# Opening of the attention phase on the Scalar engine: early activation-table warm-up and a new order of the first exponentials and the max copies

A Trainium2 kernel in raw Bass, reviewed for correctness before it was run.

## The reference

~~~python
import numpy as np
import jax
import jax.numpy as jnp
def _softmax(x, axis=-1):
    return jax.nn.softmax(x, axis=axis)
def _gelu(x):
    return jax.nn.gelu(x, approximate=True)
def _silu(x):
    return jax.nn.silu(x)
def _sigmoid(x):
    return jax.nn.sigmoid(x)
def _layernorm(x, axis=-1, eps=1e-05):
    m = jnp.mean(x, axis=axis, keepdims=True)
    v = jnp.var(x, axis=axis, keepdims=True)
    return (x - m) / jnp.sqrt(v + eps)
def _scatter_add(tgt, idx, src, axis=0):
    return tgt.at[idx].add(src)
def _segment_sum(src, seg, n):
    return jax.ops.segment_sum(src, seg, n)
kernel_name = 'mk_macaron_d2_jaxref_r8_87f0fd'
def setup_inputs(seed: int=0):
    np.random.seed(seed)
    _w = jnp.asarray
    def _L0_attn_setup():
        import jax, jax.numpy as jnp
        import numpy as np
        import math
        D_MODEL = 128
        N_HEADS = 16
        HEAD_DIM = D_MODEL // N_HEADS
        BAND_RADIUS = 2
        BAND_VAL = 0.1
        def _band_mask(S, dtype):
            i = jnp.arange(S)
            band = (jnp.abs(i[:, None] - i[None, :]) <= BAND_RADIUS).astype(dtype) * BAND_VAL
            return band[None, None, :, :]
        key = jax.random.key(seed)
        ks = jax.random.split(key, 12)
        B, S = (4, 256)
        scale = 1.0 / math.sqrt(D_MODEL)
        inp = {'x': jax.random.normal(ks[0], (B, S, D_MODEL), dtype=jnp.float32), 'ocr_context': jax.random.normal(ks[1], (B, S, D_MODEL), dtype=jnp.float32), 'Wq': jax.random.normal(ks[2], (D_MODEL, D_MODEL), dtype=jnp.float32) * scale, 'bq': jnp.zeros((D_MODEL,), dtype=jnp.float32), 'Wk': jax.random.normal(ks[3], (D_MODEL, D_MODEL), dtype=jnp.float32) * scale, 'bk': jnp.zeros((D_MODEL,), dtype=jnp.float32), 'Wv': jax.random.normal(ks[4], (D_MODEL, D_MODEL), dtype=jnp.float32) * scale, 'bv': jnp.zeros((D_MODEL,), dtype=jnp.float32), 'Wo': jax.random.normal(ks[5], (D_MODEL, D_MODEL), dtype=jnp.float32) * scale, 'bo': jnp.zeros((D_MODEL,), dtype=jnp.float32), 'ocr_bias': jax.random.normal(ks[6], (D_MODEL,), dtype=jnp.float32)}
        return inp
    _L0_attn_in = _L0_attn_setup()
    def _L0_ffn_setup():
        import jax, jax.numpy as jnp
        import numpy as np
        D_MODEL = 128
        M = 64
        INNER = 16
        key = jax.random.key(seed)
        ks = jax.random.split(key, 9)
        def init(k, shape, fan_in):
            bound = 1.0 / np.sqrt(fan_in)
            return jax.random.uniform(k, shape, jnp.float32, -bound, bound)
        x = jax.random.normal(ks[0], (16, 512, D_MODEL), dtype=jnp.float32)
        Win = init(ks[1], (D_MODEL, M), D_MODEL)
        bin_ = init(ks[2], (M,), D_MODEL)
        W1 = init(ks[3], (M, INNER), 1)
        b1 = init(ks[4], (M, INNER), 1)
        W2 = init(ks[5], (M, INNER), INNER)
        b2 = init(ks[6], (M,), INNER)
        Wout = init(ks[7], (M, D_MODEL), M)
        bout = init(ks[8], (D_MODEL,), M)
        return {'x': x, 'Win': Win, 'bin_': bin_, 'W1': W1, 'b1': b1, 'W2': W2, 'b2': b2, 'Wout': Wout, 'bout': bout}
    _L0_ffn_in = _L0_ffn_setup()
    def _L1_attn_setup():
        import jax, jax.numpy as jnp
        import numpy as np
        from math import sqrt
        N_HEAD = 16
        W_SCALE = 0.02
        def _reference_tuple_inner(x, W_dq, W_uq, W_dkv, W_uk, W_uv, W_o):
            B, T, C = x.shape
            nh = N_HEAD
            hs = C // nh
            n_kvl = W_dkv.shape[0]
            k_eff = (W_dq.T @ W_uq.T @ W_uk).reshape(nh, hs, n_kvl)
            v_eff = jnp.transpose((W_uv.T @ W_o.T).reshape(n_kvl, nh, hs), (1, 0, 2))
            c_kv = x @ W_dkv.T
            q = x @ W_dq.T @ W_uq.T
            q = q.reshape(B, T, nh, hs)
            q_lat = jnp.einsum('bqhd,hdl->bhql', q, k_eff)
            attn = jnp.einsum('bhql,bkl->bhqk', q_lat, c_kv) / sqrt(hs)
            causal = jnp.tril(jnp.ones((T, T), dtype=bool))
            attn = jnp.where(causal[None, None], attn, -jnp.inf)
            attn = jax.nn.softmax(attn, axis=-1)
            y_lat = jnp.einsum('bhqk,bkl->bhql', attn, c_kv)
            y = jnp.einsum('bhql,hld->bqhd', y_lat, v_eff).reshape(B, T, C)
            return (y, c_kv)
        key = jax.random.key(seed)
        ks = jax.random.split(key, 7)
        B, T, C = (2, 256, 128)
        QL, KVL = (64, 64)
        return {'x': jax.random.normal(ks[0], (B, T, C), dtype=jnp.float32), 'W_dq': jax.random.normal(ks[1], (QL, C), dtype=jnp.float32) * W_SCALE, 'W_uq': jax.random.normal(ks[2], (C, QL), dtype=jnp.float32) * W_SCALE, 'W_dkv': jax.random.normal(ks[3], (KVL, C), dtype=jnp.float32) * W_SCALE, 'W_uk': jax.random.normal(ks[4], (C, KVL), dtype=jnp.float32) * W_SCALE, 'W_uv': jax.random.normal(ks[5], (C, KVL), dtype=jnp.float32) * W_SCALE, 'W_o': jax.random.normal(ks[6], (C, C), dtype=jnp.float32) * W_SCALE}
    _L1_attn_in = _L1_attn_setup()
    def _L1_ffn_setup():
        import jax, jax.numpy as jnp
        import numpy as np
        BLOCK = 16
        _GRID = jnp.array([0.0, 0.5, 1.0, 1.5, 2.0, 3.0, 4.0, 6.0], dtype=jnp.float32)
        _MID = jnp.array([0.25, 0.75, 1.25, 1.75, 2.5, 3.5, 5.0], dtype=jnp.float32)
        def fp4_quant_dequant(x):
            shape = x.shape
            xb = x.reshape(shape[:-1] + (shape[-1] // BLOCK, BLOCK))
            scale = jnp.max(jnp.abs(xb), axis=-1, keepdims=True) / 6.0
            scale = jnp.maximum(scale, jnp.float32(1e-12))
            xn = xb / scale
            idx = jnp.searchsorted(_MID, jnp.abs(xn))
            q = _GRID[idx] * jnp.sign(xn) * scale
            return q.reshape(shape)
        def fp4_linear(x, w):
            xq = fp4_quant_dequant(x)
            wq = fp4_quant_dequant(w)
            return jnp.einsum('bsk,nk->bsn', xq, wq)
        key = jax.random.key(seed)
        k1, k2, k3, k4 = jax.random.split(key, 4)
        H, I = (128, 352)
        x = jax.random.normal(k1, (4, 512, H), dtype=jnp.float32)
        w_gate = jax.random.normal(k2, (I, H), dtype=jnp.float32) * 0.02
        w_up = jax.random.normal(k3, (I, H), dtype=jnp.float32) * 0.02
        w_down = jax.random.normal(k4, (H, I), dtype=jnp.float32) * 0.02
        return {'x': x, 'w_gate': w_gate, 'w_up': w_up, 'w_down': w_down}
    _L1_ffn_in = _L1_ffn_setup()
    _d = {'L0_attn_x': _L0_attn_in['x'], 'L0_attn_ocr_context': _L0_attn_in['ocr_context'], 'L0_attn_Wq': _L0_attn_in['Wq'], 'L0_attn_bq': _L0_attn_in['bq'], 'L0_attn_Wk': _L0_attn_in['Wk'], 'L0_attn_bk': _L0_attn_in['bk'], 'L0_attn_Wv': _L0_attn_in['Wv'], 'L0_attn_bv': _L0_attn_in['bv'], 'L0_attn_Wo': _L0_attn_in['Wo'], 'L0_attn_bo': _L0_attn_in['bo'], 'L0_attn_ocr_bias': _L0_attn_in['ocr_bias'], 'L0_ffn_Win': _L0_ffn_in['Win'], 'L0_ffn_bin_': _L0_ffn_in['bin_'], 'L0_ffn_W1': _L0_ffn_in['W1'], 'L0_ffn_b1': _L0_ffn_in['b1'], 'L0_ffn_W2': _L0_ffn_in['W2'], 'L0_ffn_b2': _L0_ffn_in['b2'], 'L0_ffn_Wout': _L0_ffn_in['Wout'], 'L0_ffn_bout': _L0_ffn_in['bout'], 'L1_attn_W_dq': _L1_attn_in['W_dq'], 'L1_attn_W_uq': _L1_attn_in['W_uq'], 'L1_attn_W_dkv': _L1_attn_in['W_dkv'], 'L1_attn_W_uk': _L1_attn_in['W_uk'], 'L1_attn_W_uv': _L1_attn_in['W_uv'], 'L1_attn_W_o': _L1_attn_in['W_o'], 'L1_ffn_w_gate': _L1_ffn_in['w_gate'], 'L1_ffn_w_up': _L1_ffn_in['w_up'], 'L1_ffn_w_down': _L1_ffn_in['w_down']}
    _x0 = _d['L0_attn_x']
    _d['L0_attn_x'] = jax.random.normal(jax.random.fold_in(jax.random.key(seed), 1), (8, 256, 128), dtype=_x0.dtype)
    del _x0
    return _d
def reference(L0_attn_x, L0_attn_ocr_context, L0_attn_Wq, L0_attn_bq, L0_attn_Wk, L0_attn_bk, L0_attn_Wv, L0_attn_bv, L0_attn_Wo, L0_attn_bo, L0_attn_ocr_bias, L0_ffn_Win, L0_ffn_bin_, L0_ffn_W1, L0_ffn_b1, L0_ffn_W2, L0_ffn_b2, L0_ffn_Wout, L0_ffn_bout, L1_attn_W_dq, L1_attn_W_uq, L1_attn_W_dkv, L1_attn_W_uk, L1_attn_W_uv, L1_attn_W_o, L1_ffn_w_gate, L1_ffn_w_up, L1_ffn_w_down):
    def _L0_attn_ref(x, ocr_context, Wq, bq, Wk, bk, Wv, bv, Wo, bo, ocr_bias):
        import jax, jax.numpy as jnp
        import numpy as np
        import math
        D_MODEL = 128
        N_HEADS = 16
        HEAD_DIM = D_MODEL // N_HEADS
        BAND_RADIUS = 2
        BAND_VAL = 0.1
        def _band_mask(S, dtype):
            i = jnp.arange(S)
            band = (jnp.abs(i[:, None] - i[None, :]) <= BAND_RADIUS).astype(dtype) * BAND_VAL
            return band[None, None, :, :]
        B, S, _ = x.shape
        q = x @ Wq.T + bq + ocr_bias
        k = x @ Wk.T + bk
        v = x @ Wv.T + bv
        q = q.reshape(B, S, N_HEADS, HEAD_DIM).transpose(0, 2, 1, 3)
        k = k.reshape(B, S, N_HEADS, HEAD_DIM).transpose(0, 2, 1, 3)
        v = v.reshape(B, S, N_HEADS, HEAD_DIM).transpose(0, 2, 1, 3)
        scores = jnp.einsum('bhsd,bhtd->bhst', q, k) / math.sqrt(HEAD_DIM)
        scores = scores + _band_mask(S, scores.dtype)
        attn = jax.nn.softmax(scores, axis=-1)
        out = jnp.einsum('bhst,bhtd->bhsd', attn, v)
        out = out.transpose(0, 2, 1, 3).reshape(B, S, D_MODEL)
        return out @ Wo.T + bo
    def _L0_ffn_ref(x, Win, bin_, W1, b1, W2, b2, Wout, bout):
        import jax, jax.numpy as jnp
        import numpy as np
        D_MODEL = 128
        M = 64
        INNER = 16
        s = jnp.einsum('btd,dm->btm', x, Win) + bin_
        h = jax.nn.relu(s[..., None] * W1 + b1)
        g = jnp.einsum('btmh,mh->btm', h, W2) + b2
        out = jnp.einsum('btm,md->btd', g, Wout) + bout
        return out
    def _L1_attn_ref(x, W_dq, W_uq, W_dkv, W_uk, W_uv, W_o):
        import jax, jax.numpy as jnp
        import numpy as np
        from math import sqrt
        N_HEAD = 16
        W_SCALE = 0.02
        def _reference_tuple_inner(x, W_dq, W_uq, W_dkv, W_uk, W_uv, W_o):
            B, T, C = x.shape
            nh = N_HEAD
            hs = C // nh
            n_kvl = W_dkv.shape[0]
            k_eff = (W_dq.T @ W_uq.T @ W_uk).reshape(nh, hs, n_kvl)
            v_eff = jnp.transpose((W_uv.T @ W_o.T).reshape(n_kvl, nh, hs), (1, 0, 2))
            c_kv = x @ W_dkv.T
            q = x @ W_dq.T @ W_uq.T
            q = q.reshape(B, T, nh, hs)
            q_lat = jnp.einsum('bqhd,hdl->bhql', q, k_eff)
            attn = jnp.einsum('bhql,bkl->bhqk', q_lat, c_kv) / sqrt(hs)
            causal = jnp.tril(jnp.ones((T, T), dtype=bool))
            attn = jnp.where(causal[None, None], attn, -jnp.inf)
            attn = jax.nn.softmax(attn, axis=-1)
            y_lat = jnp.einsum('bhqk,bkl->bhql', attn, c_kv)
            y = jnp.einsum('bhql,hld->bqhd', y_lat, v_eff).reshape(B, T, C)
            return (y, c_kv)
        return _reference_tuple_inner(x, W_dq, W_uq, W_dkv, W_uk, W_uv, W_o)[0]
    def _L1_ffn_ref(x, w_gate, w_up, w_down):
        import jax, jax.numpy as jnp
        import numpy as np
        BLOCK = 16
        _GRID = jnp.array([0.0, 0.5, 1.0, 1.5, 2.0, 3.0, 4.0, 6.0], dtype=jnp.float32)
        _MID = jnp.array([0.25, 0.75, 1.25, 1.75, 2.5, 3.5, 5.0], dtype=jnp.float32)
        def fp4_quant_dequant(x):
            shape = x.shape
            xb = x.reshape(shape[:-1] + (shape[-1] // BLOCK, BLOCK))
            scale = jnp.max(jnp.abs(xb), axis=-1, keepdims=True) / 6.0
            scale = jnp.maximum(scale, jnp.float32(1e-12))
            xn = xb / scale
            idx = jnp.searchsorted(_MID, jnp.abs(xn))
            q = _GRID[idx] * jnp.sign(xn) * scale
            return q.reshape(shape)
        def fp4_linear(x, w):
            xq = fp4_quant_dequant(x)
            wq = fp4_quant_dequant(w)
            return jnp.einsum('bsk,nk->bsn', xq, wq)
        gate = fp4_linear(x, w_gate)
        y = fp4_linear(x, w_up)
        h = jax.nn.silu(gate) * y
        return fp4_linear(h, w_down)
    x = L0_attn_x
    x = x + 0.5 * _L0_ffn_ref(_layernorm(x, axis=-1), L0_ffn_Win, L0_ffn_bin_, L0_ffn_W1, L0_ffn_b1, L0_ffn_W2, L0_ffn_b2, L0_ffn_Wout, L0_ffn_bout)
    x = x + _L0_attn_ref(_layernorm(x, axis=-1), L0_attn_ocr_context, L0_attn_Wq, L0_attn_bq, L0_attn_Wk, L0_attn_bk, L0_attn_Wv, L0_attn_bv, L0_attn_Wo, L0_attn_bo, L0_attn_ocr_bias)
    x = x + 0.5 * _L0_ffn_ref(_layernorm(x, axis=-1), L0_ffn_Win, L0_ffn_bin_, L0_ffn_W1, L0_ffn_b1, L0_ffn_W2, L0_ffn_b2, L0_ffn_Wout, L0_ffn_bout)
    x = x + 0.5 * _L1_ffn_ref(_layernorm(x, axis=-1), L1_ffn_w_gate, L1_ffn_w_up, L1_ffn_w_down)
    x = x + _L1_attn_ref(_layernorm(x, axis=-1), L1_attn_W_dq, L1_attn_W_uq, L1_attn_W_dkv, L1_attn_W_uk, L1_attn_W_uv, L1_attn_W_o)
    x = x + 0.5 * _L1_ffn_ref(_layernorm(x, axis=-1), L1_ffn_w_gate, L1_ffn_w_up, L1_ffn_w_down)
    return x
_drawn_inputs = setup_inputs
def setup_inputs(seed=0):
    import zlib
    import numpy as np
    out = dict(_drawn_inputs(seed))
    spreads = {'L0_attn_bq': (0.0, 0.585),
     'L0_attn_bk': (0.0, 0.8),
     'L0_attn_bv': (0.0, 0.1),
     'L0_attn_bo': (0.0, 0.1)}
    factors = {'L0_ffn_bin_': 8.0,
     'L1_attn_W_dq': 8.0,
     'L1_attn_W_uq': 8.0,
     'L1_attn_W_dkv': 8.0,
     'L1_attn_W_uk': 8.0,
     'L1_attn_W_uv': 8.0,
     'L1_attn_W_o': 8.0,
     'L1_ffn_w_gate': 5.845,
     'L1_ffn_w_up': 5.617,
     'L1_ffn_w_down': 5.64}
    for name, (base, spread) in spreads.items():
        noise = np.random.default_rng([zlib.crc32(name.encode()), seed]).standard_normal(out[name].shape)
        drawn = base * np.exp(spread * noise) if base else spread * noise
        out[name] = jnp.asarray(drawn.astype(out[name].dtype))
    for name, factor in factors.items():
        out[name] = (out[name] * factor).astype(out[name].dtype)
    return out
~~~

## The kernel before

This version passed the check below.

Parts that the change does not touch are left out, as marked.

~~~python
import math
import numpy as np
from functools import partial
import concourse.bass as bass
from concourse import mybir
from contextlib import ExitStack
B, S, D = 8, 256, 128
P = 128
H, HD = 16, 8
NT = B * S // P
M, INNER = 64, 16
KVL, QL = 64, 64
FI = 352
BLK = 16
NPART = 3
NCYC = 2 * NPART - 1
NQK = NPART * NPART * HD
NST = NQK + NPART
EPS = 1e-5
BAND = 2
BAND_UNIT = 10.0
BAND_GAIN = math.exp(0.1)
QSCALE = BAND_UNIT / HD ** 0.5
HH = H // 2
NPAIR = INNER // 2
HA = 5
ND = INNER - 2 * HA
NEG = -1e30
ROUND = 1.5 * 2.0 ** 22
EXP_BITS = 0x7F800000
TIE_DOWN = 1.0 - 2.0 ** -22
SIX = 6.0 * (1.0 - 2.0 ** -22)
SQ_SCALE = (0.185 * 2.0 ** 22) ** 0.5
SQ_BIAS = 149.0 * 2.0 ** 15
BPAD = BLK + 1
NBX, NBH = 2 * D // BLK, 2 * FI // BLK
PACKED = [("bin2", 1), ("w1", NPAIR), ("b1", NPAIR), ("w2", NPAIR), ("b2", 1), ("win", 2 * M), ("wout", D), ("bout", D),
# ... lines 38 to 41 left out
PK_FFN = sum(w for _, w in PACKED[:10])
def build(nc, A, out_d):
    f32, bf16, i32 = mybir.dt.float32, mybir.dt.bfloat16, mybir.dt.int32
    ALU, ACT, AX = mybir.AluOpType, mybir.ActivationFunctionType, mybir.AxisListType
    ctx = ExitStack()
    sems = {}
    def sem(name):
        if name not in sems:
            sems[name] = ctx.enter_context(nc.semaphore(name))
        return sems[name]
    with ctx:
        def sb(name, shape, dt=f32):
            return ctx.enter_context(nc.sbuf_tensor(name, shape, dt))
        psum = ctx.enter_context(nc.psum_tensor("psum", [P, 8, 512], f32))
# ... lines 56 to 111 left out
        q_dram = nc.dram_tensor("q_dram", (2, B, NPART, HD, H, S), bf16).ap()
        k_dram = nc.dram_tensor("k_dram", (2, B, NCYC, HD, H, S), bf16).ap()
# ... lines 114 to 138 left out
        fx_q = [sb(f"fx_q{i}", [P, 2 * D]) for i in range(4)]
        sq_bias = sb("sq_bias", [P, 1])
        table = sb("table", [P, 1])
        eps_t = sb("eps_t", [P, 2])
        band_f = xbuf["v"][:, 0:P + 2 * BAND]
# ... lines 144 to 218 left out
        NEARLY = 2
# ... lines 220 to 363 left out
        NSAVE = 16 * 3
        def proj_phase(inst, nu0, tu0, x_ready, entry, q_ready, k_ready, between):
# ... lines 366 to 386 left out
            def act_first(act, u, par, which, tag):
                act.wait_ge(sem(f"p_{tag}ps"), u + 1)
                if not l0:
                    for el in range(2):
                        act.wait_ge(sem(f"p_dram{u % 4}{el}"), NSAVE)
# ... lines 392 to 438 left out
            def act_body(act, k, par, there):
                if there(0):
                    xT_act(act, k + (tu0 - p0), par, "p_vps", k - 1, bx)
                second = k - 1 == p0 and not l0
                if there(1):
                    act_second(act, k - 1, 1 - par, 0, "q")
                if second:
                    act_second(act, k - 1, 1 - par, 1, "k")
                if there(1) and not l0:
                    act_v(act, k - 1)
                if there(0):
                    act_first(act, k, par, 0, "q")
                if there(1) and not second:
                    act_second(act, k - 1, 1 - par, 1, "k")
                if there(0):
# ... lines 454 to 462 left out
            def dve_body(dve, k, par, there):
                if there(1) and not there(0) and l0:
                    dve_v(dve, k - 1)
                if there(0):
# ... lines 467 to 497 left out
        PR = HH // 2
        HEAD = [2 * (t % 4) + t // 4 for t in range(HH)]
        def value_rows(t):
            return t[:].rearrange("p k (n g) (x r) -> p (k n) (g x) r", g=2, x=2)
        MASKED = (3, 4)
        GR = HH // 4
        NSTACK = 16 * 2 * NPART
        NROW = 16
        def attn_phase(inst):
# ... lines 507 to 629 left out
            def pool_mask(pool, qd, slot, p):
# ... lines 631 to 633 left out
                if l0:
# ... lines 635 to 637 left out
                    ins = nc.gpsimd.tensor_tensor(wide, wide, bandw[:].unsqueeze(1).unsqueeze(1).to_broadcast([P, 2, 2, P]), ALU.mult)
                if not l0:
                    nc.gpsimd.tensor_tensor(gate[:, PR * slot + p:PR * slot + p + 1], mhalf[:, 0:1], mhalf[:, 0:1], ALU.add)
                    diag = pexp[p].rearrange("p e (t c) -> p e t c", t=2)[:, :, :, 0:P]
# ... lines 642 to 644 left out
            def dve_mask(dve, p):
# ... lines 646 to 649 left out
                nc.vector.tensor_tensor(wide, wide, bandw[:].unsqueeze(1).unsqueeze(1).to_broadcast([P, 2, 2, P]),
                                        ALU.mult).then_inc(sem("a_mskd"), 1)
            def act_maxT(act, qd, slot):
                act.wait_ge(sem("a_nT"), 4 * qd + (slot + 1))
                wait(act, f"a_row{(slot - 2) % 4}", NROW * (qd + (1 if slot >= 2 else 0)))
                nc.scalar.activation(nmT[slot % 2][:], bank[3][0:NPART * HH * 2, 0:P], ACT.Copy).then_inc(sem("a_nTc"), 1)
            def act_ou(act, qd, slot):
                act.wait_ge(sem("a_pv"), GR * 4 * qd + GR * (slot + 1))
                wait(act, "a_ouT", 4 * qd + (slot - 1))
                nc.scalar.activation(ou[slot % 2][:].rearrange("p t q -> p (t q)"), bank[2][:, 0:S], ACT.Copy).then_inc(sem("a_ou"), 1)
            def act_oT(act, qd, bpar):
                act.wait_ge(sem("a_oT"), 2 * qd + (bpar + 1))
                wait(act, "a_yps", 2 * qd + bpar)
                nc.scalar.activation(oT[:].rearrange("d t q -> d (t q)"), bank[3][:, 0:2 * P], ACT.Copy).then_inc(sem("a_oTc"), 1)
            def dve_max(dve, qd, slot, p):
                if p == 0:
                    wait(dve, "a_n2", 4 * qd + (slot - 1))
                for e in range(2):
                    h = 2 * p + e
                    dve.wait_ge(sem("a_s"), HH * 4 * qd + (HH * slot + h + 1))
                    if l0:
                        nc.vector.tensor_reduce(nm[slot % 2][:, HEAD[h]], bank[e].rearrange("p (t k) -> p t k", t=2), AX.X, ALU.max,
                                                negate=True).then_inc(sem("a_max"), 1)
                    else:
                        nc.vector.tensor_reduce(nm3[slot % 2][:, HEAD[h]], bank[e][:, 0:3 * P].rearrange("p (t k) -> p t k", t=3), AX.X, ALU.max,
                                                negate=True).then_inc(sem("a_max"), 1)
            def dve_causal(dve, qd, slot):
                dve.wait_ge(sem("a_max"), HH * 4 * qd + HH * (slot + 1))
                n = nm3[slot % 2]
                nc.vector.tensor_tensor(n[:, :, 1], n[:, :, 1], n[:, :, 2], ALU.min).then_inc(sem("a_nm"), 1)
            def pool_split(pool, qd, slot):
                u = 4 * qd + slot
                if l0:
                    pool.wait_ge(sem("a_max"), HH * 4 * qd + HH * (slot + 1))
                else:
                    pool.wait_ge(sem("a_nm"), u - (4 * q0 - 1))
                g, m = nc.gpsimd, nm[slot % 2][:] if l0 else nm3[slot % 2][:, :, 0:2]
                b, r, z = nmb[slot % 2], nmr[:].rearrange("p (h t) -> p h t", t=2), zero[:].rearrange("p (h t) -> p h t", t=2)
                hi, mid, lo = (b[:, i].rearrange("p (h t) -> p h t", t=2) for i in range(NPART))
                wait(pool, "a_nT", u - 1)
                g.tensor_tensor(hi, m, z, ALU.add).then_inc(sem("a_n1"), 1)
                pool.wait_ge(sem("a_n1"), u + 1)
                g.tensor_tensor(r, m, hi, ALU.subtract).then_inc(sem("a_n2"), 1)
                pool.wait_ge(sem("a_n2"), u + 1)
                g.tensor_tensor(mid, r, z, ALU.add).then_inc(sem("a_n3"), 1)
                pool.wait_ge(sem("a_n3"), u + 1)
                g.tensor_tensor(lo, r, mid, ALU.subtract).then_inc(sem("a_n4"), 1)
            def dve_norm(dve, qd, slot):
                u = 4 * qd + slot
                dve.wait_ge(sem("a_ouT"), 4 * qd + (slot + 1))
                wait(dve, "a_o", u)
                ps = bank[3][:, 0:2 * P].rearrange("p (t h r) -> p t h r", t=2, h=HH)
                nc.vector.reciprocal(rsum[:], ps[:, :, :, HD:HD + 1]).then_inc(sem("a_rs"), 1)
                dve.wait_ge(sem("a_rs"), u + 1)
                if slot % 2 == 0:
                    if l0:
                        wait(dve, "a_oT", 2 * qd + slot // 2 - 1)
                    else:
                        wait(dve, "a_x", 2 * (qd - q0) + slot // 2 - 1)
                nc.vector.tensor_tensor(o_sb[slot // 2][:, :, heads(slot):heads(slot) + HH], ps[:, :, :, 0:HD],
                                        rsum[:].to_broadcast([P, 2, HH, HD]), ALU.mult).then_inc(sem("a_o"), 1)
            def dve_y(dve, qd, bpar):
                dve.wait_ge(sem("a_yps"), 2 * qd + (bpar + 1))
                xs = tiles(4 * (qd - q0) + 2 * bpar, 2)
                nc.vector.tensor_tensor(xs, bank[3][:, 0:2 * P].rearrange("p (t d) -> p t d", t=2), xs, ALU.add).then_inc(sem("a_y"), 1)
            def pool_x(pool, qd, bpar):
                pool.wait_ge(sem("a_o"), 4 * qd + (2 * bpar + 2))
                xs = tiles(4 * (qd - q0) + 2 * bpar, 2)
                nc.gpsimd.tensor_tensor(xs, xs, o_sb[bpar][:].rearrange("p t h d -> p t (h d)"), ALU.add).then_inc(sem("a_x"), 1)
            def neighbour(qd, slot, by):
                return (qd + (slot + by) // 4, (slot + by) % 4)
            def unit(eng, which, qd, slot, has_prev, has_prev2, has_1, has_2, has_3, extra=lambda point: None):
                extra("begin")
                prev, prev2, n1, n2, n3 = (neighbour(qd, slot, k) for k in (-1, -2, 1, 2, 3))
                done = has_prev and slot % 2 == 0
                late = l0 and has_prev2 and slot % 2 == 1
                db, yb = (prev[0], prev[1] // 2), (prev2[0], prev2[1] // 2)
                if which == "sp":
                    if has_3 and has_prev:
                        sp_stack(eng, *n3)
                    if has_1 and has_prev:
                        sp_rows(eng, *n1)
                final_band = l0 and not has_1
                if which == "pool" and not final_band:
                    pool_mask(eng, qd, slot, 0)
                    pool_mask(eng, qd, slot, 1)
                    extra("mask1")
                    if has_2 and slot % 2 == 0:
                        pool_vb(eng, n2[0], n2[1] // 2)
                    pool_mask(eng, qd, slot, 2)
                    pool_mask(eng, qd, slot, 3)
                    extra("mask3")
                    if has_2:
                        pool_split(eng, *n2)
                    if done and not l0:
                        pool_x(eng, *db)
                if which == "pe":
                    opening = int(not has_prev)
                    if has_2:
                        pe_scores(eng, *n2, 0, opening, 2)
                    if has_prev:
                        pe_shifted(eng, qd, slot, 0)
                    if late:
                        pe_y(eng, *yb)
                    if has_prev:
                        pe_shifted(eng, qd, slot, 1)
                    extra("shifted1")
                    if has_2:
                        pe_scores(eng, *n2, 1, opening, 2)
                    if has_prev:
                        pe_values(eng, *prev, 1)
                    if has_2:
                        pe_scores(eng, *n2, 2, opening, 2)
                    if has_1 and has_prev:
                        pe_maxT(eng, *n1)
                    pe_shifted(eng, qd, slot, 2)
                    pe_idle(eng, opening, 2)
                    pe_shifted(eng, qd, slot, 3)
                    if has_prev:
                        if has_1:
                            eng.wait_ge(sem("a_nTc"), 4 * n1[0] + (n1[1] + 1))
                        pe_ouT(eng, *prev)
                    if has_2:
                        pe_scores(eng, *n2, 3, opening, 2)
                    pe_values(eng, qd, slot, 0)
                    if done and l0:
                        pe_oT(eng, *db)
                if which == "act":
                    if has_prev:
                        act_exp(eng, qd, slot, 0)
                        act_exp(eng, qd, slot, 1)
                    if has_1 and not has_2 and not l0:
                        act_maxT(eng, *n1)
                    if has_prev:
                        act_ou(eng, *prev)
                    if has_1 and has_prev and (has_2 or l0):
                        act_maxT(eng, *n1)
                    extra("maxT")
                    act_exp(eng, qd, slot, 2)
                    act_exp(eng, qd, slot, 3)
                    if done and l0:
                        act_oT(eng, *db)
                if which == "dve":
                    if has_2:
                        dve_max(eng, *n2, 0)
                    if late:
                        dve_y(eng, *yb)
                    if has_2:
                        dve_max(eng, *n2, 1)
                    extra("max1")
                    if has_2:
                        dve_max(eng, *n2, 2)
                    if final_band:
                        dve_mask(eng, 0)
                        dve_mask(eng, 1)
                    if has_prev:
                        dve_norm(eng, *prev)
                    if final_band:
                        dve_mask(eng, 2)
                    if has_2:
                        dve_max(eng, *n2, 3)
                        if not l0:
                            dve_causal(eng, *n2)
                extra("end")
            def saved(sp, c, els=range(2)):
                for e in els:
                    sp.wait_ge(sem(f"p_dram{c}{e}"), NSAVE * (inst + 1))
            def prefetch(eng, which):
                if which == "sp":
                    eng.wait_ge(sem("c_const"), 16 * 3)
                    saved(eng, 0, [0])
                    sp_stack(eng, q0, 0)
                    sp_stack(eng, q0, 1)
                    saved(eng, 0, [1])
                    sp_stack(eng, q0, 2)
            def front(eng, which, slot):
                if l0 and slot == 0 and which in ("pe", "pool"):
                    eng.wait_ge(sem("c_masks"), 1)
                if l0 and slot == 0 and which == "pe":
                    eng.wait_ge(sem("c_ba"), 6)
                if slot == 0:
                    if which == "pool" or which == "pe" and l0:
                        eng.wait_ge(sem("p_v"), 4 * inst + 4)
                if slot == 1 and which == "pe":
                    if not l0:
                        eng.wait_ge(sem("p_v"), 4 * inst + 4)
                    for tag in "qk":
                        eng.wait_ge(sem(f"p_{tag}r"), 4 * inst + 4)
                if which == "pe":
                    for p in range(PR):
                        pe_scores(eng, q0, slot, p, 1)
                        if slot == 1 and p == 1:
                            pe_maxT(eng, q0, 0)
                    if slot == 1:
                        pe_shifted(eng, q0, 0, 0)
                        pe_shifted(eng, q0, 0, 1)
                        pe_maxT(eng, q0, 1)
                if which == "dve":
                    for p in range(PR):
                        dve_max(eng, q0, slot, p)
                    if not l0:
                        dve_causal(eng, q0, slot)
                if which == "sp":
                    sp_rows(eng, q0, slot)
                    if slot == 0:
                        sp_stack(eng, q0, 3)
                if which == "act":
                    if slot == 1:
                        act_exp(eng, q0, 0, 0)
                        act_exp(eng, q0, 0, 1)
                    act_maxT(eng, q0, slot)
                if which == "pool":
                    if slot == 0:
                        pool_vb(eng, q0, 0)
                    pool_split(eng, q0, slot)
            def quad(eng, which, n, beside, loop=lambda qd, slot, point: None, final=lambda slot, point: None):
                if which == "sp" and n < 2:
                    for c in ((1,), (2, 3))[n]:
                        saved(eng, c)
                if n == 0:
                    for slot in range(4):
                        unit(eng, which, q0, slot, slot > 0, slot > 1, True, True, True)
                elif n == 1:
                    if l0:
                        with eng.Fori(q0 + 1, q0 + 3) as i:
                            for slot in range(4):
                                unit(eng, which, i, slot, True, True, True, True, True)
                    else:
                        for i in range(q0 + 1, q0 + 3):
                            for slot in range(4):
                                unit(eng, which, i, slot, True, True, True, True, True, partial(loop, i, slot))
                else:
                    for slot in range(4):
                        beside(slot)
                        unit(eng, which, q0 + 3, slot, True, True, slot < 3, slot < 2, slot < 1, partial(final, slot))
            def back(eng, which, ffn=None):
                if which == "pe":
                    if ffn:
                        ffn["lead"](eng, which, "xT")
                    pe_values(eng, *last_slot, 1)
                    if ffn:
                        ffn["lead"](eng, which, "s")
                    pe_ouT(eng, *last_slot)
                if which == "act":
                    if ffn:
                        ffn["lead"](eng, which, "xT")
                    act_ou(eng, *last_slot)
                    if ffn:
                        ffn["lead"](eng, which, "s")
                if which == "dve":
                    dve_norm(eng, *last_slot)
                if l0:
                    if which == "pe":
                        pe_oT(eng, q0 + 3, 1)
                        pe_y(eng, q0 + 3, 1)
                    if which == "act":
                        act_oT(eng, q0 + 3, 1)
                        if ffn:
                            ffn["lead"](eng, which, "h")
                    if which == "dve":
                        if ffn:
                            ffn["lead"](eng, which, "next")
                        dve_y(eng, q0 + 3, 1)
                elif which == "pool":
                    pool_x(eng, q0 + 3, 1)
            return dict(prefetch=prefetch, front=front, quad=quad, back=back)
        STEPS = 8
        def quant_step(dve, n, src, width, bf, tag, count, par):
            nb = width // BLK
            def blocks(t):
                return t.rearrange("p (b k) -> p b k", k=BLK)
            am, sc, rr, rs = (bf[k][:, 0:nb] for k in ("am", f"sc{par}", "rr", "rs"))
            v, p, t = (bf[k][:, 0:width] for k in "vpt")
            if n == 1:
                wait(dve, f"{tag}s", count - 2)
            if n > 0:
                dve.wait_ge(sem(f"{tag}{n - 1}"), count)
            if n == 0:
                ins = nc.vector.tensor_reduce(am, blocks(src), AX.X, ALU.max, apply_absolute_value=True)
            elif n == 1:
                ins = nc.vector.tensor_scalar(sc, am, 1.0 / 6.0, 1e-12, ALU.mult, ALU.max)
            elif n == 2:
                ins = nc.vector.reciprocal(rr, sc)
            elif n == 3:
                ins = nc.vector.tensor_scalar(rs, rr, TIE_DOWN, None, ALU.mult)
            elif n == 4:
                return
            elif n == 5:
                ins = nc.vector.tensor_scalar(p.bitcast(i32), v.bitcast(i32), EXP_BITS, None, ALU.bitwise_and)
            elif n == 6:
                ins = nc.vector.tensor_scalar(p, p, 1.0, ROUND, ALU.max, ALU.mult)
            else:
                ins = nc.vector.tensor_tensor(t, p, v, ALU.add)
            ins.then_inc(sem(f"{tag}{n}"), 1)
        def quant_v_pool(pool, src, width, bf, tag, count):
            nb = width // BLK
            pool.wait_ge(sem(f"{tag}3"), count)
            nc.gpsimd.tensor_tensor(bf["v"][:, 0:width].rearrange("p (b k) -> p b k", k=BLK), src.rearrange("p (b k) -> p b k", k=BLK),
                                    bf["rs"][:, 0:nb].unsqueeze(2).to_broadcast([P, nb, BLK]), ALU.mult).then_inc(sem(f"{tag}4"), 1)
        def quant_pool(pool, dst, width, bf, tag, count, par, readers):
            nb = width // BLK
            p, t = (bf[k][:, 0:width] for k in "pt")
            pool.wait_ge(sem(f"{tag}7"), count)
            nc.gpsimd.tensor_tensor(t, t, p, ALU.subtract).then_inc(sem(f"{tag}8"), 1)
            pool.wait_ge(sem(f"{tag}8"), count)
            for name, v in readers:
                wait(pool, name, v)
            nc.gpsimd.tensor_tensor(dst.rearrange("p (b k) -> p b k", k=BLK), t.rearrange("p (b k) -> p b k", k=BLK),
                                    bf[f"sc{par}"][:, 0:nb].unsqueeze(2).to_broadcast([P, nb, BLK]), ALU.mult).then_inc(sem(f"{tag}s"), 1)
        KB = (P, P, FI - 2 * P)
        def fp4_phase(inst, nu0, x_ready, entry):
            d0 = 8 * inst
            def blocks(t):
                return t.rearrange("p (b k) -> p b k", k=BLK)
            def spread(t, nb):
                return t.unsqueeze(2).to_broadcast([P, nb, BLK])
            def halves(t):
                return t[:].rearrange("p (t n) -> p t n", t=2)
            late = inst == 1
            GB, UB, TB, OB = (0, 4, 3, 2) if late else (1, 3, 5, 0)
            GROUPED = 6 if late else 0
            def turn(u):
                r = u - d0
                return d0 + (r // 2 if r < GROUPED else r - GROUPED // 2)
            def norm(u):
                r = u - d0
                nu = nu0 + (turn(u) - d0 if late else r // 2)
                return nu, nu % 2, 0 if late else 2 * (r % 2)
            def pad(u, par):
                return xpad[u - d0] if late else xpad[par]
            def x_am(u, par):
                return xam_q[:, (u - d0) * NBX:(u - d0 + 1) * NBX] if late else xbuf[f"am{par}"][:]
            def x_rr(u):
                return xrr_q[:, 0:NBX] if late else xbuf["rr"][:]
            def x_rs(u):
                return xrs_q[:, (u - d0) * NBX:(u - d0 + 1) * NBX] if late else xbuf["rs"][:]
            def xq(u, par):
                return fx_q[(u - d0) % 4] if late else fx_q[par]
            ROUNDED = 3 if late else 0
            def stepped(u):
                return u - d0 >= ROUNDED
            def alone(u):
                return u - d0 >= GROUPED
            hq_flat = [hq[i][:].rearrange("p t n -> p (t n)") for i in range(2)]
            tile_blocks = NBX // 2
            def pe_x_transpose(pe, u, par):
                pe.wait_ge(sem("xo"), u + 1)
                wait(pe, "d_sg", u)
                for t in range(2):
                    last = nc.tensor.transpose(bank[GB + t][:, FI:FI + P], xq(u, par)[:, t * D:(t + 1) * D], ident[:])
                last.then_inc(sem("d_xTps"), 1)
            def pe_gate(pe, u, par):
                pe.wait_ge(sem("d_xT"), u + 1)
                for t in range(2):
                    last = nc.tensor.matmul(bank[GB + t][:, 0:FI], fxT[par][:, t * P:(t + 1) * P], wgT[:], start=True, stop=True)
                last.then_inc(sem("d_gps"), 1)
            def pe_up(pe, u, par):
                wait(pe, "d_h", u)
                for t in range(2):
                    last = nc.tensor.matmul(bank[UB + t][:, 0:FI], fxT[par][:, t * P:(t + 1) * P], wuT[:], start=True, stop=True)
                last.then_inc(sem("d_ups"), 1)
            def pe_o_transpose(pe, u, par):
                pe.wait_ge(sem("ho"), u + 1)
                for c in range(3):
                    if c == 2:
                        pe.wait_ge(sem("d_x"), u + 1)
                    for t in range(2):
                        out = bank[(TB, TB, OB)[c]][0:KB[c], (c % 2) * 2 * P + t * P:(c % 2) * 2 * P + (t + 1) * P]
                        last = nc.tensor.transpose(out, hq[par][:, t, c * P:c * P + KB[c]], ident[:])
                last.then_inc(sem("d_hTps"), 1)
            def pe_o(pe, u, par):
                pe.wait_ge(sem("d_hT"), u + 1)
                for t in range(2):
                    for c in range(3):
                        last = nc.tensor.matmul(bank[OB][:, (2 + t) * P:(3 + t) * P], hT[par][0:KB[c], c, t * P:(t + 1) * P], wdT[0:KB[c], c],
                                                start=(c == 0), stop=(c == 2))
                last.then_inc(sem("d_ops"), 1)
            def act_center(act, u, par):
                nu, lp, o = norm(u)
                act.wait_ge(sem("ln_mv"), nu + 1)
                if not late:
                    wait(act, "xv", u - 1)
                for t in range(2):
                    last = nc.scalar.activation(pad(u, par)[:, t * tile_blocks:(t + 1) * tile_blocks, 0:BLK], blocks(x[:, 2 * (u - d0) + t]),
                                                ACT.Identity, bias=mv[lp][:, o + t, 0:1], scale=-1.0)
                last.then_inc(sem("xcen"), 1)
            def act_scale(act, u, par):
                nu, lp, o = norm(u)
                act.wait_ge(sem("ln_rstd"), nu + 1)
                act.wait_ge(sem("xcen"), turn(u) + 1)
                for t in range(2):
                    xs = pad(u, par)[:, t * tile_blocks:(t + 1) * tile_blocks, 0:BLK]
                    last = nc.scalar.activation(xs, xs, ACT.Copy, scale=rstd[lp][:, o + t:o + t + 1])
                if late or o == 2:
                    last.then_inc(sem("ln_xn"), 1)
                else:
                    last.then_inc(sem("xhalf"), 1)
            def act_x_magic(act, u):
                act.wait_ge(sem("xv"), u + 1)
                wait(act, "xM", u)
                nc.scalar.activation(xbuf["S"][:], xbuf["v"][:], ACT.Square, scale=SQ_SCALE).then_inc(sem("xS"), 1)
                act.wait_ge(sem("xS"), u + 1)
                wait(act, "xq", u)
                nc.scalar.activation(xbuf["M"][:], xbuf["S"][:], ACT.Identity, bias=sq_bias[:, 0:1]).then_inc(sem("xM"), 1)
            def act_x_six(act, u):
                act.wait_ge(sem("xrr"), turn(u) + 1)
                if not late:
                    wait(act, "xv", u)
                nc.scalar.activation(x_rs(u), x_rr(u), ACT.Copy, scale=SIX).then_inc(sem("xrs"), 1)
            def act_h_square(act, u, par):
                act.wait_ge(sem("hv"), u + 1)
# ... lines 1061 to 1075 left out
            def dve_stats(dve, u, par):
                nu, lp, o = norm(u)
                if not late:
                    if o == 0:
                        ln_stats(dve, nu, lp, 2 * (u - d0), 4, x_ready(u - d0))
# ... lines 1081 to 1091 left out
            def pool_rstd(pool, u, par):
                nu, lp, o = norm(u)
                if not late:
                    if o == 0:
                        ln_pool(pool, nu, lp, 4)
# ... lines 1097 to 1233 left out
            def dve_x_scales(dve, u, par):
# ... lines 1235 to 1238 left out
                else:
                    dve.wait_ge(sem("xhalf"), (u - d0) // 2 + 1)
                if not late:
                    wait(dve, "xo", u - 1)
                nc.vector.tensor_reduce(x_am(u, par), pad(u, par)[:], AX.X, ALU.max, apply_absolute_value=True).then_inc(sem("xam"), 1)
# ... lines 1244 to 1323 left out
            def pe_body(pe, k, par, there):
                if there(5) and (k - 5 > d0 or not late):
                    pe_up(pe, k - 5, 1 - par)
                if there(4):
# ... lines 1328 to 1365 left out
            def filling(eng, which, part):
# ... lines 1367 to 1372 left out
                if at == ("act", "first"):
                    nc.scalar.activation(table[:], sq_bias[:], ACT.Silu)
                if at == ("act", "norms"):
                    act_center(eng, d0, 0)
# ... lines 1377 to 1389 left out
        NW = 3
# ... lines 1391 to 1678 left out
        NLOAD = 16 * (2 + 4)
        @block.gpsimd
        def _(pool):
# ... lines 1682 to 1696 left out
            g.memset(eps_t[:], EPS)
            g.memset(sq_bias[:], SQ_BIAS)
            g.memset(hh[:, :, BLK:], 6e-12)
            pool.wait_ge(sem("c_z"), 2)
# ... lines 1701 to 1743 left out
def kernel(**inputs):
# ... lines 1745 to 1750 left out
    A = {k: nc.dram_tensor(f"in_{k}", a.shape, mybir.dt.from_np(a.dtype), kind="ExternalInput").ap() for k, a in host.items()}
    out_d = nc.dram_tensor("out_x", (B, S, D), mybir.dt.float32, kind="ExternalOutput").ap()
# ... lines 1753 to 1755 left out
~~~

## The change

In the second layer, the Scalar engine runs a one-column Exp into the scratch tile `table` as attention opens, so that the switch to the exponential's table set is paid while the engine would otherwise wait. In both layers the copy of slot 1's transposed maxima moves ahead of the second exponential of slot 0. The rows DMA for slot 1 can then start earlier, while the remaining exponential work follows.

~~~diff
--- before.py
+++ after.py
@@ -853,12 +853,15 @@
                     sp_rows(eng, q0, slot)
                     if slot == 0:
                         sp_stack(eng, q0, 3)
                 if which == "act":
+                    if slot == 0 and not l0:
+                        nc.scalar.activation(table[:], sq_bias[:], ACT.Exp)
                     if slot == 1:
                         act_exp(eng, q0, 0, 0)
+                    act_maxT(eng, q0, slot)
+                    if slot == 1:
                         act_exp(eng, q0, 0, 1)
-                    act_maxT(eng, q0, slot)
                 if which == "pool":
                     if slot == 0:
                         pool_vb(eng, q0, 0)
                     pool_split(eng, q0, slot)
~~~

## The check

The check is the build for the chip, then a run in the instruction-level simulator with its race detector on. The run must end, and the outputs must be finite and agree with the reference within bounds. The ways it can end:

A. it passes
B. a data race: two accesses to the same memory (SBUF, PSUM or DRAM) that nothing orders, a PSUM bank conflict among them
C. a semaphore race: a wait that different increments can meet, or an increment or clear that is not ordered with a wait and can change what the wait sees
D. deadlock or hang: instructions wait on each other for ever, whether the build finds the cycle, the simulator stops, or the run times out
E. NaN or inf turns up in an output or on the way
F. wrong values: finite, but they differ from the reference by more than the check allows
G. a read of memory that was never written or still holds another tile's data, or an access out of bounds
H. the build refuses the kernel: no space, an operand or instruction that the hardware rules do not allow, or a check of the builder such as low-precision accumulation
I. the chip stops the program with an error

## The review, before the run

**Order on ACT.** The old order was maxT(0), exp(0,0), exp(0,1), maxT(1). The new one is maxT(0), exp(0,0), maxT(1), exp(0,1). The same instructions run the same number of times. Unit 0 issues no `act_maxT`, because `has_prev` is false there, so `a_nTc` still gets one increment per slot.

**Deadlock.** `act_maxT(q0, 1)` waits for `a_nT` at 4·q0+2.
- PE supplies it from `pe_maxT(eng, q0, 1)`, which follows `pe_shifted(eng, q0, 0, 1)`.
- That shifted pair needs the slot 0 rows, hence maxT(0), which is already done. The old front issued both the p = 0 and the p = 1 pair before `pe_maxT`, and on ACT exp(0,0) still comes before maxT(1). In steady units PE also issues shifted 0 and 1 before shifted 2.
- `pe_maxT(1)` also needs `pool_split` of slot 1, which hangs on `a_max` for slot 1 and so on the slot 1 scores. PE issues those earlier.
- `wait(pool, "a_nT", u - 1)` asks for nothing from slot 1. The full body of `pe_shifted` is hidden, but nothing shown makes `pe_maxT(1)` need exp(0,1).

**Orderings that could be lost.** Previously `a_nTc` at 4·q0+2 implied that exp(0,1) had finished. Two consumers matter.
- `sp_rows(q0, 1)` moves `nmT[1]`. It touches neither exp(0,1)'s PSUM banks nor `pexp[1]`.
- The later `pe_ouT` and `pe_maxT` writes go to bank 3, where the read that `a_nTc` announces is that of `act_maxT` itself.
- Pool masks and value matmuls consume the exponentials in unit 0 and later, and the exponentials keep their relative order.

**`nmT` reuse.** `wait(act, f"a_row{(slot - 2) % 4}", ...)` with slot 1 asks for `a_row3` at 16·q0. Earlier quads supply that, so moving the copy earlier changes nothing.

**`table`.** Only ACT is shown writing it, and no shown code reads it. The new write and the earlier Silu warm-up are separated by many cross-engine round trips. Between them ACT also passes `act_scale`'s wait for `xcen`, which `act_center` raises on ACT after the Silu. No write-after-write race is visible.

**`sq_bias`.** Pool sets it at the start. `act_x_magic` of the first FP4 phase already uses it as a bias before this attention, so it is initialised. Shapes are [P, 1] on both sides, as in the existing Silu call. No build rule is threatened.

**Numerics of the warm-up.** This is the doubtful place. The new line is `nc.scalar.activation(table[:], sq_bias[:], ACT.Exp)`, with no scale or bias given.
- `g.memset(sq_bias[:], SQ_BIAS)` with `SQ_BIAS = 149.0 * 2.0 ** 15` puts 4,882,432 in every partition.
- An fp32 exponential overflows above about 88.7, so all 128 results are +inf.
- The line that looks like its model, `nc.scalar.activation(table[:], sq_bias[:], ACT.Silu)`, is harmless with the same operand: silu of 4,882,432 is about 4,882,432.
- The Trainium skill's page "ScalarE: Activation LUTs" says exp overflows far positive. The ACTIVATE still evaluates real data even when only its table load is wanted.

The infinity never reaches `out_x`, since nothing shown reads `table`. The outcome therefore depends on whether the simulator rejects a non-finite result when an instruction writes it, or only in values later read or returned. The rest of the kernel keeps intermediates finite: `NEG = -1e30` in place of minus infinity, and the 1e-12 floor in the scale. The guard `not l0` is certainly taken in the second layer, so this instruction runs. An input such as `eps_t[:, 0:1]`, or `scale=0.0`, would load the same table with a finite result.

**Output values.** The reorder changes no operand, and the dummy result is unused. Finite wrong values are unlikely.

The least trustworthy place is the Exp of `sq_bias`.

A 0.29, B 0.04, C 0.01, D 0.03, E 0.59, F 0.01, G 0.01, H 0.01, I 0.01

Forecast: E

## The result

The version produced NaN or inf.

~~~text
NonfiniteError: dt.float32@sq_bias_set:[[1, 128], [1, 1]]_acted has 128 nonfinite elements, 100%
~~~

## The repair

A later version passed the same check. Against the failing version:

~~~diff
--- before.py
+++ after.py
@@ -849,19 +849,19 @@
                         dve_max(eng, q0, slot, p)
                     if not l0:
                         dve_causal(eng, q0, slot)
                 if which == "sp":
                     sp_rows(eng, q0, slot)
                     if slot == 0:
                         sp_stack(eng, q0, 3)
                 if which == "act":
                     if slot == 0 and not l0:
-                        nc.scalar.activation(table[:], sq_bias[:], ACT.Exp)
+                        nc.scalar.activation(table[:], mhalf[:, 0:1], ACT.Exp)
                     if slot == 1:
                         act_exp(eng, q0, 0, 0)
                     act_maxT(eng, q0, slot)
                     if slot == 1:
                         act_exp(eng, q0, 0, 1)
                 if which == "pool":
                     if slot == 0:
                         pool_vb(eng, q0, 0)
                     pool_split(eng, q0, slot)
~~~

## Why

**The fault.** The change adds one line under `if slot == 0 and not l0:`:

`nc.scalar.activation(table[:], sq_bias[:], ACT.Exp)`

Its input is set by `g.memset(sq_bias[:], SQ_BIAS)`, with `SQ_BIAS = 149.0 * 2.0 ** 15`. That is 149 × 32,768 = 4,882,432 in each of the 128 partitions. The call gives no scale or bias, so the function sees that number unchanged. An fp32 exponential overflows a little above 88.7, so all 128 results are infinite.

**The tool's message.** It matches in three ways:
- The operand is named `sq_bias_set`, the buffer the new line reads.
- Its access pattern `[[1, 128], [1, 1]]` is 128 partitions of one element, the shape of `sq_bias`.
- "128 nonfinite elements, 100%" follows from a constant input.

The suffix `_acted` fits the result of an activation rather than the stored constant, which is finite. Nothing in the message concerns `out_x`. The run was stopped by the value on the way.

**Why the model line did no harm.** The kernel already has `nc.scalar.activation(table[:], sq_bias[:], ACT.Silu)`. For large positive inputs silu returns nearly its input, so the result is about 4,882,432 and finite. The version with that line passed. The new line keeps the output and input of that idiom and changes only the function, and the function is what decides whether the operand is in range.

**The repair.** Only the input changes: `sq_bias[:]` becomes `mhalf[:, 0:1]`. The instruction still runs Exp into `table`, at the same place and under the same guard, so the warm-up is kept. The definition of `mhalf` is not shown. Its name suggests minus one half, whose exponential is about 0.61. The passing run shows that whatever it holds gives a result the check accepts. This removes the overflow itself; the checker was not loosened.

**What has nothing to do with it.** In the repaired version `act_maxT(eng, q0, slot)` still stands before `act_exp(eng, q0, 0, 1)`. The new order of slot 1's max copy and the second exponential therefore passed the check. The `not l0` guard, the `table` output and the placement before `act_maxT` are also unchanged.

**What stays open.** No code shown reads `table`, but parts of the kernel are left out, so whether the infinity could have reached `out_x` with the checker off was not run. Whether the warm-up saves time was not run either.

## On a chip

Probably no harm to the answer: whatever the chip's Exp gives for this operand would land in `table`, which no shown code reads, and no skill page says that an ACTIVATE with a non-finite result stops the chip. This rests on the shown part of the code and the absence of such a rule; it was not run on a chip.

## The review in hindsight

The forecast was right, and the deciding step was to put the number into the function: "puts 4,882,432 in every partition", then "all 128 results are +inf". The comparison with the Silu line on the same operand explained why an idiom that had passed became unsafe when only the function name changed.

The review left open "whether the simulator rejects a non-finite result when an instruction writes it", which is why A kept 0.29. The run answered that: the message names the result of the activation itself, although no shown code reads `table`.

Its other main suspicion, the moved `act_maxT`, was closed as safe, and the repaired version passes with that move in place. Of the inputs it proposed, `eps_t[:, 0:1]` or `scale=0.0`, neither was run; the actual repair follows the same idea with another operand, whose name suggests a small constant.

## What to carry to other kernels

A dummy activation issued only to bring in a table set still evaluates its operand, and a non-finite result fails this check even where no shown code reads it. When such a call is copied with a different function, work out the function at the operand's actual constant: an operand that is safe under Silu can overflow under Exp. Check that the input is written, and that write ordered, before the call, and that its value gives a finite result under the new function; a small value is no guarantee for every function.
